# A change to a kernel

A Trainium2 kernel in raw Bass. Each change is traced through the code before it is run; then its result is given, and at the end why.

## The inputs

The reference program's inputs, by name, type and shape:

~~~text
L0_attn_h: float32 [2, 2048, 256]
L0_attn_gamma: float32 [256]
L0_attn_beta: float32 [256]
L0_attn_Wq: float32 [256, 1024]
L0_attn_bq: float32 [1024]
L0_attn_Wk: float32 [256, 1024]
L0_attn_bk: float32 [1024]
L0_attn_Wv: float32 [256, 1024]
L0_attn_bv: float32 [1024]
L0_attn_Wo: float32 [1024, 256]
L0_attn_bo: float32 [256]
L0_ffn_w_gate: int32 [768, 256]
L0_ffn_w_up: int32 [768, 256]
L0_ffn_w_down: int32 [256, 768]
~~~

## The kernel

This version passes the check below. Parts that the changes do not touch are left out, as marked.

~~~python
from contextlib import ExitStack
import concourse.bass as bass
from concourse import mybir
ALU = mybir.AluOpType
ACT = mybir.ActivationFunctionType
AX = mybir.AxisListType
F32 = mybir.dt.float32
F32R = mybir.dt.float32r
BF16 = mybir.dt.bfloat16
I32 = mybir.dt.int32
P = 128
BATCH, SEQ, DM = 2, 2048, 256
HEADS, DK = 16, 64
HALF = DK // 2
HID = 768
PAIRS = HEADS // 2
TT = SEQ // P
KC = DM // P
MC = HID // P
QKV = 3 * P
TG = 4
GROUPS = TT // TG
NB = 512
BLOCKS = SEQ // NB
OC = HEADS * DK // P
# ... lines 26 to 28 left out
MASKED = -1e30
UNITS = [(b, j, max(0, j - 4 * b) * P) for b in range(BLOCKS) for j in range(4 * b + 4)]
# ... lines 31 to 48 stand in the diff
        def sb(name, shape, dt):
            return ctx.enter_context(nc.sbuf_tensor(name, shape, dt))
        def sem(name):
            return ctx.enter_context(nc.semaphore(name))
        cos_sb = sb("cos_sb", [P, SEQ], F32)
        sin_sb = sb("sin_sb", [P, SEQ], F32)
# ... lines 55 to 58 left out
        ones_f = sb("ones_f", [P, DK], F32)
# ... lines 60 to 63 left out
        b_qk = sb("b_qk", [P, 2, 2], F32)
# ... lines 65 to 76 left out
        ln_inv = sb("ln_inv", [P, TG], F32)
        pause = sb("pause", [P, 1], F32)
        with ExitStack() as ctx_attn:
            def sba(name, shape, dt):
                return ctx_attn.enter_context(nc.sbuf_tensor(name, shape, dt))
            hn = sba("hn", [P, 2, KC, SEQ], F32R)
# ... lines 83 to 90 stand in the diff
            v1 = sba("v1", [P, TT, P], F32)
            aux = sba("aux", [P, NB], F32R)
            o_sum = sba("o_sum", [P, NB], F32)
            r_t = sba("r_t", [P, NB], F32)
            r_b = sba("r_b", [P, NB], F32)
            o_n = sba("o_n", [P, NB], F32)
# ... lines 97 to 104 stand in the diff
        wo_raw = sb("wo_raw", [P, OC * DM], F32)
        silu_g = [wo_raw[:, 512 * i:512 * (i + 1)] for i in range(2)]
        hid_f = [wo_raw[:, 512 * i:512 * (i + 1)] for i in range(2, 4)]
        wo_raw = wo_raw[:, :]
        wo_hl = split_sb("wo_hl", OC * DM)
        wg_raw = sb("wg_raw", [P, KC * HID], I32)[:, :]
        wu_raw = sb("wu_raw", [P, KC * HID], I32)[:, :]
        wd_raw = sb("wd_raw", [P, MC * DM], I32)[:, :]
        wg_hl = split_sb("wg_hl", KC * HID)
        wu_hl = split_sb("wu_hl", KC * HID)
# ... lines 115 to 134 stand in the diff
        z_ps = ctx.enter_context(nc.psum_tensor("z_ps", [P, TG * DM], F32))[:, :]
        gu_bank = [gu_ps[:, i, :] for i in range(4)]
# ... lines 137 to 148 left out
        a_lo = sem("a_lo")
        w_in = sem("w_in")
        b_in = sem("b_in")
        w_hi = sem("w_hi")
# ... lines 153 to 160 stand in the diff
        qk_lo = sem("qk_lo")
        v_proj = sem("v_proj")
        v_done = sem("v_done")
        m_scored = sem("m_scored")
        maxed = sem("maxed")
# ... lines 166 to 168 left out
        aux_done = sem("aux_done")
        scored = sem("scored")
        exped = sem("exped")
        summed = sem("summed")
        pv_done = sem("pv_done")
        o_out = sem("o_out")
        r_done = sem("r_done")
        r_turned = sem("r_turned")
# ... lines 177 to 210 left out
        FIRST, MIDDLE, LAST = "first", "middle", "last"
# ... lines 212 to 217 left out
        def group_units(g):
            return range(GU * g, GU * g + GU)
# ... lines 220 to 224 left out
        def _(sp):
# ... lines 226 to 248 left out
            with sp.Fori(0, BATCH) as b:
                def load_ffn(dst, src, k, done):
                    sp.dma_start(dst.rearrange("p (k n) -> p k n", k=k),
                                 src.rearrange("(k p) n -> p k n", p=P)).then_inc(done, 16)
# ... lines 253 to 258 left out
                                 .rearrange("a (t p) d -> p (a t) d", p=P)).then_inc(hg_in, 16)
                def store_out(rows):
# ... lines 261 to 272 stand in the diff
                    sp.dma_start(attn[bass.ds(b, 1), bass.ds(head_rows, P), blk * NB:(blk + 1) * NB]
                                 .rearrange("a p n -> (a p) n"), o_n[:, :]).then_inc(o_stored, 16)
# ... lines 275 to 299 stand in the diff
                sp.wait_ge(w_lo, split)
# ... lines 301 to 307 stand in the diff
                sp.wait_ge(o_stored, all_stored)
                load_o(0)
                with sp.Fori(0, GROUPS - 1) as g:
                    c = b * GROUPS + g
                    split_o, added = sp.snap(c * OC + OC), sp.snap(c + 1)
                    next_rows = sp.snap(g * (TG * P) + TG * P)
# ... lines 314 to 322 left out
                with sp.Fori(0, GROUPS - 1) as g:
                    done, rows = sp.snap(b * GROUPS + g + 2), sp.snap(g * (TG * P))
                    sp.wait_ge(tile_done, done)
# ... lines 326 to 329 left out
            sp.wait_ge(w_in, 48 * (BATCH * PAIRS + 1))
            sp.wait_ge(b_in, 32 * (BATCH * PAIRS + 1))
            sp.wait_ge(out_stored, 16 * BATCH * GROUPS + 16)
        @block.gpsimd
        def _(pool):
            pool.wait_ge(primed, 1)
            with pool.Fori(0, BATCH) as b:
# ... lines 337 to 359 stand in the diff
        def _(act):
            act.wait_ge(const_in, 16 * 8)
# ... lines 362 to 366 left out
            with act.Fori(0, BATCH) as b:
                def weights(n):
                    act.wait_ge(w_in, n * 48 + 48)
                    if n is not pair_0:
# ... lines 371 to 388 stand in the diff
                def evict_o(n, blk):
                    act.wait_ge(pv_done, n * NG + (BLOCK_ENDS[blk] + 1))
                    act.wait_ge(normed, n * BLOCKS + (blk + 1))
# ... lines 392 to 401 stand in the diff
                      .then_inc(exped, 1)
                def attn_hi(c, k, first):
                    act.wait_ge(o_in, c * 16 + 16)
                    if not first:
                        act.wait_ge(y_done, c)
                    nc.scalar.activation(o_t[0][:, 512 * k:512 * (k + 1)], o_raw[:, k, :], ACT.Copy).then_inc(c_hi, 1)
                def split_ffn(n):
# ... lines 409 to 413 left out
                    nc.scalar.activation(dst[0], raw, ACT.Copy).then_inc(cw_hi, 1)
                def pair(kind, it, par, pr):
# ... lines 416 to 433 stand in the diff
                act.wait_ge(out_stored, b * (16 * GROUPS) + 16)
                weights(pair_0)
                def affine(i):
                    g, k = i // KC, i % KC
                    act.wait_ge(a_turned, b * 8 + (i + 1))
                    if i >= 2:
                        act.wait_ge(a_lo, b * 8 + (i - 1))
                    nc.scalar.activation(hn_f[i % 2], a_bank[i % 2], ACT.Identity,
                                         bias=bet[:, k:k + 1], scale=gam[:, k:k + 1]).then_inc(a_affine, 1)
                    act.wait_ge(a_affine, b * 8 + (i + 1))
                    nc.scalar.activation(hn[:, 0, k, 512 * g:512 * (g + 1)], hn_f[i % 2], ACT.Copy)\
# ... lines 445 to 462 stand in the diff
                def root(n):
                    act.wait_ge(ln_eps, n + 1)
                    nc.scalar.activation(ln_dev[:, :], ln_mv[:, :, 1], ACT.Sqrt).then_inc(ln_std, 1)
                def ffn_hi(c, turns):
                    act.wait_ge(ln_rows, c * TG + TG)
                    nc.scalar.activation(x1_keep, x1_g, ACT.Copy).then_inc(x_kept, 1)
                    for k in range(KC):
                        act.wait_ge(x_turned, c * KC + (k + 1))
# ... lines 471 to 506 left out
        def _(dve):
# ... lines 508 to 539 left out
            with dve.Fori(0, BATCH) as b:
                def weights(n):
                    dve.wait_ge(w_hi, n + 1)
                    nc.vector.tensor_tensor(w_hl[:, 1, :, :], w_raw[:, :, :, :].rearrange("p k j n -> p k (j n)"),
                                            w_hl[:, 0, :, :].bitcast(F32), ALU.subtract).then_inc(w_lo, 1)
                def maximum(n, m):
                    t, c, w = MUNITS[m]
                    dve.wait_ge(m_scored, n * NM + (m + 1))
                    parts = t // TG + 1
                    dst = mc[:, t // TG, t % TG, :] if parts == 1 else mpart[:, t % 2, :, c]
                    nc.vector.tensor_reduce(dst, m_ps[:, :, 0:w], AX.X, ALU.max, negate=True).then_inc(maxed, 1)
                    if parts > 1 and c == parts - 1:
                        dve.wait_ge(maxed, n * NM + (m + 1))
                        nc.vector.tensor_reduce(mc[:, t // TG, t % TG, :], mpart[:, t % 2, :, 0:parts],
                                                AX.X, ALU.min).then_inc(m_rows, 1)
                def spread(n, blk, first=False):
                    if blk == 0:
                        dve.wait_ge(maxed, n * NM + TG)
                    else:
                        dve.wait_ge(m_rows, n * (TT - TG) + TG * blk)
                    if not first:
# ... lines 561 to 563 left out
                def values(n, c, par, i):
# ... lines 565 to 590 stand in the diff
                    dve.wait_ge(r_inv, n * BLOCKS + (blk + 1))
                    nc.vector.transpose(r_b[:, :], r_i[:, :].unsqueeze(2).broadcast_to([P, NB // 32, 32])).then_inc(r_back, 1)
                def divide(n, blk):
# ... lines 594 to 596 left out
                    nc.vector.tensor_tensor(o_n[:, :], o_sum[:, :], r_b[:, :], ALU.mult).then_inc(normed, 1)
# ... lines 598 to 606 left out
                def pair(kind, it, par, pr):
# ... lines 608 to 630 stand in the diff
                dve.wait_ge(out_stored, b * (16 * GROUPS) + 16)
                weights(n)
                def rest(i):
                    g, k = i // KC, i % KC
                    dve.wait_ge(a_hi, b * 8 + (i + 1))
                    nc.vector.tensor_tensor(hn[:, 1, k, 512 * g:512 * (g + 1)], hn_f[i % 2],
                                            hn[:, 0, k, 512 * g:512 * (g + 1)].bitcast(F32), ALU.subtract)\
# ... lines 638 to 671 stand in the diff
                    for t in range(TG):
                        nc.vector.bn_stats(ln_stat[:, t, :], x[:, t * DM:(t + 1) * DM]).then_inc(ln_stats, 1)
# ... lines 674 to 678 left out
                    nc.vector.tensor_scalar(ln_mv[:, :, 1], ln_mv[:, :, 1], EPS, None, ALU.add).then_inc(ln_eps, 1)
# ... lines 680 to 682 left out
                    for t in range(TG):
                        nc.vector.tensor_scalar(x[:, t * DM:(t + 1) * DM], x[:, t * DM:(t + 1) * DM],
                                                ln_mv[:, t, 0:1], ln_inv[:, t:t + 1],
                                                ALU.subtract, ALU.mult).then_inc(rows_done, 1)
                def add_residual(c, first):
                    dve.wait_ge(hg_in, c * 16 + 16)
                    dve.wait_ge(y_done, c + 1)
                    if not first:
                        dve.wait_ge(x_kept, c)
                        dve.wait_ge(x_turned, c * KC)
# ... lines 693 to 765 left out
        def _(pe):
            def product(dst, lhs, rhs, first=True, last=True):
                nc.tensor.matmul(dst, lhs[0], rhs[0], start=first, stop=False)
                nc.tensor.matmul(dst, lhs[1], rhs[0], start=False, stop=False)
                return nc.tensor.matmul(dst, lhs[0], rhs[1], start=False, stop=last)
# ... lines 771 to 773 left out
            with pe.Fori(0, BATCH) as b:
                def turn_input(i):
                    g, k = i // KC, i % KC
# ... lines 777 to 780 left out
                    for j in range(TG):
# ... lines 782 to 796 stand in the diff
                        for k in range(KC):
                            last = product(v_bank[i][:, t * P:(t + 1) * P], [hn[:, x, k, here] for x in range(2)],
                                           [w_hl[:, x, k, 2 * P:3 * P] for x in range(2)],
                                           first=(k == 0), last=(k == KC - 1))
                    last.then_inc(v_proj, 1)
# ... lines 802 to 808 stand in the diff
                        last = nc.tensor.matmul(m_ps[:, a, 0:w], qk[par][rows, 0, q], qk[par][rows, 1, k],
                                                start=True, stop=not diag)
                    if diag:
                        for x in range(2):
                            for a, rows in enumerate(halves):
                                last = nc.tensor.matmul(m_ps[:, a, w - P + DK * x:w - P + DK * (x + 1)],
                                                        mask_b[rows, 2 + x, :], id_b[rows, :], start=False, stop=x == 1)
                    last.then_inc(m_scored, 1)
                def scores(kind, it, par, u):
                    blk, j, q0 = UNITS[u]
                    if kind is not FIRST or u >= 2:
# ... lines 820 to 826 stand in the diff
                    diag = j >= 4 * blk
                    for a, rows in enumerate(halves):
                        nc.tensor.matmul(dst[a], qk[par][rows, 1, k], qk[par][rows, 0, q], start=True, stop=False)
                    for a, rows in enumerate(halves):
                        nc.tensor.matmul(dst[a], qk[par][rows, 1, k], qk[par][rows, 2, q], start=False, stop=False)
                    for a, rows in enumerate(halves):
                        nc.tensor.matmul(dst[a], qk[par][rows, 3, k], qk[par][rows, 0, q], start=False, stop=False)
                    for a, rows in enumerate(halves):
                        last = nc.tensor.matmul(dst[a], ones_r[rows, :], aux[rows, q0:NB], start=False, stop=not diag)
                    if diag:
                        for x in range(2):
                            for a, rows in enumerate(halves):
                                last = nc.tensor.matmul(s_ps[:, two + a, q0 + DK * x:q0 + DK * (x + 1)],
                                                        mask_b[rows, x, :], id_b[rows, :], start=False, stop=x == 1)
                    last.then_inc(scored, 1)
                def turn_maxima(n, blk):
                    pe.wait_ge(mz_done, n * BLOCKS + (blk + 1))
                    for t in range(TG):
                        last = nc.tensor.transpose(x_ps[:, t * P:(t + 1) * P], mz[:, t, :], id_f[:, :])
                    last.then_inc(m_turned, 1)
                def weigh(kind, it, par, g):
                    for u in group_units(g):
                        blk, j, q0 = UNITS[u]
                        n = 4 * blk + 4
                        pe.wait_ge(exped, it * NU + (u + 1))
                        if j == 0:
                            pe.wait_ge(v_done, it * BLOCKS + (blk + 1))
                            if blk > 0 or kind is not FIRST:
                                pe.wait_ge(o_out, it * BLOCKS + blk)
                        for a, rows in enumerate(halves):
                            last = nc.tensor.matmul(o_ps[rows, q0:NB], v[par][:, j, rows], pt[:, u % SLOTS, a, q0:NB],
# ... lines 858 to 949 stand in the diff
                weigh(LAST, last_pair, 1, NG - 1)
                pe.wait_ge(r_turned, last_pair * BLOCKS + 3)
                sums(last_pair, BLOCKS - 1)
                def project_out(c, t0, t1):
                    for t in range(t0, t1):
                        for k in range(OC):
                            last = product(y_ps[:, t * DM:(t + 1) * DM],
                                           [x[:, 512 * k + t * P:512 * k + (t + 1) * P] for x in o_t],
                                           [x[:, k * DM:(k + 1) * DM] for x in wo_hl],
                                           first=(k == 0), last=(k == OC - 1))
                    if t1 == TG:
                        last.then_inc(y_done, 1)
                def turn_x1(c):
                    pe.wait_ge(ln_rows, c * TG + TG)
                    for k in range(KC):
# ... lines 965 to 967 left out
                        last.then_inc(x_turned, 1)
# ... lines 969 to 1047 left out
~~~

## The check

Each version is built for the chip and then run in the instruction-level simulator with its race detector on. The run must end, and the outputs must be finite and agree with the reference within bounds. A version can fail by a data race, a semaphore race, a deadlock, NaN or inf, wrong values, a read of memory that it has not written, or a refusal by the build. The simulator fills memory that was never written with NaN and refuses most reads of bytes that still belong to an earlier tile. The race detector takes semaphore waits and drains, with what follows from them, as order. Queue order serves between TensorE's matmuls and transposes, except in the row-tile case below; on another engine it does not order a compute instruction's write after an earlier compute instruction's read, whatever the distance. It also counts as data races, when nothing orders them, two engines on one PSUM bank and 32-partition quadrant, reads included; two matmuls from different row tiles of one tiling mode into one bank and quadrant; and two Pool instructions in which different Q7 cores both read or both write the same 16 partitions, the cores being counted from each operand's start partition. A wait on an engine's compute instruction covers its earlier compute instructions. Most reads of SBUF or PSUM bytes last written under another tensor's name are refused, padding included.

## Change 1, to the kernel above

~~~diff
--- before.py
+++ after.py
@@ -31,18 +31,21 @@
 NU = len(UNITS)
 MUNITS = [(t, c, min(NB, (t + 1) * P - c * NB)) for t in range(TT) for c in range(t // 4 + 1)]
 NM = len(MUNITS)
-GU = 4
+GU = 2
 NG = NU // GU
 AHEAD = 16
-SLOTS = 2 * GU
+SLOTS = 5
 def units_to(b):
     return sum(4 * a + 4 for a in range(b))
+XUSE = {0: "R3", 1: "M1", 2: "R0", 3: "Q0", 4: "K0", 5: "M2", 6: "R1", 7: "Q1", 8: "K1", 9: "V0", 10: "Q2", 11: "M3",
+        12: "R2", 13: "K2", 14: "V1", 15: "Q3", 16: "V2", 17: "K3", 18: "V3", 19: "M0"}
+SUMMED = {g: int(x[1]) for g, x in XUSE.items() if x[0] == "R"}
+TURN_M = {g: int(x[1]) for g, x in XUSE.items() if x[0] == "M"}
+PIECE = {g: (int(x[1]), "QK".index(x[0])) for g, x in XUSE.items() if x[0] in "QK"}
+VALUES = {g: int(x[1]) for g, x in XUSE.items() if x[0] == "V"}
+EVICTED = {(g + 1) % NG: blk for g, blk in SUMMED.items()}
 BLOCK_ENDS = [(units_to(b + 1) - 1) // GU for b in range(BLOCKS)]
-TURN_M = {0: 1, 2: 2, 5: 3, 9: 0}
-CHUNK = {2: 0, 4: 1, 6: 2, 8: 3}
-SUMMED = {1: 0, 3: 1, 6: 2, 0: 3}
-EVICTED = {2: 0, 4: 1, 7: 2, 1: 3}
-FFN_SPLIT = {5: 0, 6: 1, 7: 2, 8: 3}
+FFN_SPLIT = {9: 0, 11: 1, 13: 2, 15: 3}
 def postln_block_kernel(nc, h, gamma, beta, wqkv, bqk, bv, wo, bo, wgate_t, wup_t, wdown_t,
                         cos, sin, ident, masks, attn, out):
     with ExitStack() as ctx:
@@ -83,8 +86,9 @@
             qk0 = sba("qk0", [P, 4, SEQ], F32R)
             v0 = sba("v0", [P, TT, P], F32)
             w_hl = sba("w_hl", [P, 2, KC, QKV], F32R)
-            qr0 = sba("qr0", [P, 2, NB], F32)
-            rot0 = sba("rot0", [P, 2, NB], F32)
+            qr = sba("qr", [P, 2, NB], F32)
+            rot = sba("rot", [P, 2, NB], F32)
+            qc = sba("qc", [P, 2, 2, NB], F32)
             pt = sba("pt", [P, SLOTS, 2, NB], F32)
             acc = sba("acc", [P, 2, 2, NB], F32)
             qk1 = sba("qk1", [P, 4, SEQ], F32R)
@@ -97,8 +101,6 @@
         qk, v = [qk0, qk1], [v0, v1]
         h_all = pt[:, 0:4, :, :].rearrange("p s a n -> p (s a n)").rearrange("p (t d) -> p t d", t=TT)
         hn_f = [acc[:, i, 0, :] for i in range(2)]
-        qr = [qr0[:, :, :], pt[:, 4, :, :]]
-        rot = [rot0[:, :, :], pt[:, 5, :, :]]
         def split_sb(name, n):
             t = sb(name, [P, 2, n], F32R)
             return [t[:, 0, :], t[:, 1, :]]
@@ -115,20 +117,19 @@
         wd_hl = split_sb("wd_hl", MC * DM)
         h_g = sb("h_g", [P, TG * DM], F32)[:, :]
         x1_keep = sb("x1_keep", [P, TG * DM], F32)[:, :]
+        x1_g = sb("x1_g", [P, TG * DM], F32)[:, :]
+        out_g = sb("out_g", [P, TG * DM], F32)[:, :]
         o_raw = sb("o_raw", [P, OC, 512], F32)
         o_t = split_sb("o_t", OC * 512)
         x1_t = split_sb("x1_t", KC * 512)
         hid_t = split_sb("hid_t", MC * 512)
-        x1_g = sb("x1_g", [P, TG * DM], F32)[:, :]
-        out_g = sb("out_g", [P, TG * DM], F32)[:, :]
         with ExitStack() as ctx_ps:
             s_ps = ctx_ps.enter_context(nc.psum_tensor("s_ps", [P, 4, NB], F32))
             m_ps = ctx_ps.enter_context(nc.psum_tensor("m_ps", [P, 2, NB], F32))
             o_ps = ctx_ps.enter_context(nc.psum_tensor("o_ps", [P, NB], F32))
             x_ps = ctx_ps.enter_context(nc.psum_tensor("x_ps", [P, NB], F32))
-        q_bank = [m_ps[:, 0, :], s_ps[:, 0, :]]
-        k_bank = [m_ps[:, 1, :], s_ps[:, 1, :]]
-        v_bank = [x_ps[:, :], s_ps[:, 2, :]]
+        qk_bank = [[m_ps[:, 0, :], m_ps[:, 1, :]], [s_ps[:, 0, :], s_ps[:, 1, :]], [x_ps[:, :], x_ps[:, :]]]
+        v_bank = [x_ps[:, :], s_ps[:, 2, :], x_ps[:, :]]
         a_bank = [s_ps[:, 3, :], o_ps[:, :]]
         gu_ps = ctx.enter_context(nc.psum_tensor("gu_ps", [P, 4, 512], F32))
         y_ps = ctx.enter_context(nc.psum_tensor("y_ps", [P, TG * DM], F32))[:, :]
@@ -153,8 +154,8 @@
         w_lo = sem("w_lo")
         qk_proj = sem("qk_proj")
         qk_raw = sem("qk_raw")
-        rot_in = sem("rot_in")
-        rot_first = [sem(f"rot_first{i}") for i in range(2)]
+        rot_in = [[sem(f"rot_in{a}{i}") for i in range(2)] for a in range(2)]
+        cos_done = sem("cos_done")
         rope_mul = sem("rope_mul")
         roped = sem("roped")
         qk_hi = sem("qk_hi")
@@ -261,12 +262,12 @@
                     sp.dma_start(out[bass.ds(b, 1), bass.ds(rows, TG * P), :]
                                  .rearrange("a (t p) d -> p (a t) d", p=P),
                                  out_g.rearrange("p (t d) -> p t d", t=TG)).then_inc(out_stored, 16)
-                def swap_halves(n, c, i, swapped):
-                    done = sp.snap((n * BLOCKS + c) * 2 + 2)
+                def swap_halves(n, c, a):
+                    done = sp.snap((n * BLOCKS + c) * 2 + (a + 1))
                     sp.wait_ge(qk_raw, done)
                     for p in range(0, P, HALF):
                         q = p + HALF if p % DK == 0 else p - HALF
-                        sp.dma_start(rot[i][p:p + HALF, :, :], qr[i][q:q + HALF, :, :]).then_inc(swapped, 16)
+                        sp.dma_start(rot[p:p + HALF, a, :], qr[q:q + HALF, a, :]).then_inc(rot_in[a][c % 2], 16)
                 def store_attn(it, head_rows, blk):
                     done = sp.snap(it * BLOCKS + (blk + 2))
                     sp.wait_ge(normed, done)
@@ -275,25 +276,26 @@
                 def pair(kind, it, par, pr):
                     rows = sp.snap(pr * P)
                     for g in range(NG):
-                        if g == 0 and kind is not LAST:
+                        if g == 2 and kind is not LAST:
                             split, coming, cols = sp.snap(it + 2), sp.snap(pr + 2), sp.snap(pr * P + 2 * P)
                             sp.wait_ge(w_lo, split)
                             load_w(cols)
                             load_b(coming, cols, par)
+                        if g in PIECE and kind is not LAST:
+                            swap_halves(it + 1, *PIECE[g])
                         if g == 1 and kind is not FIRST:
                             store_attn(it - 1, sp.snap(pr * P - P), BLOCKS - 1)
                         if g == 1 and kind is LAST:
                             turned, split = sp.snap(it * NG), sp.snap(it * BLOCKS + BLOCKS)
+                            halves_split = sp.snap(it * (2 * BLOCKS) + 2 * BLOCKS)
                             sp.wait_ge(pv_done, turned)
-                            sp.wait_ge(qk_lo, split)
+                            sp.wait_ge(qk_lo, halves_split)
                             sp.wait_ge(v_done, split)
                             load_ffn(wo_raw, wo, OC, wo_in)
                             load_ffn(wg_raw, wgate_t, KC, cw_in)
                             load_ffn(wu_raw, wup_t, KC, cw_in)
                             load_ffn(wd_raw, wdown_t, MC, cw_in)
                             load_h(0)
-                        if g in CHUNK and kind is not LAST:
-                            swap_halves(it + 1, CHUNK[g], 0, rot_in)
                         if g in EVICTED and g != 1:
                             store_attn(it, rows, EVICTED[g])
                 split = sp.snap(b * PAIRS + 1)
@@ -301,7 +303,8 @@
                 load_w(P)
                 load_b(1, P, 1)
                 for c in range(BLOCKS):
-                    swap_halves(b * PAIRS, c, c % 2, rot_first[c % 2])
+                    for a in range(2):
+                        swap_halves(b * PAIRS, c, a)
                 each_pair(sp, pair, b)
                 store_attn(b * PAIRS + (PAIRS - 1), (PAIRS - 1) * P, BLOCKS - 1)
                 all_stored = sp.snap(b * (16 * BLOCKS * PAIRS) + (16 * BLOCKS * PAIRS + 16))
@@ -337,23 +340,23 @@
                 def pair(kind, it, par, pr):
                     for u in range(NU):
                         blk, j, q0 = UNITS[u]
-                        sums = acc[:, blk % 2, :, q0:NB]
-                        probs = pt[:, u % SLOTS, :, q0:NB]
                         if j == 0 and blk > 0:
                             continue
                         pool.wait_ge(exped, it * NU + (u + 1))
                         if j <= 1 and (kind is not FIRST or blk >= 2):
                             pool.wait_ge(r_done, it * BLOCKS + (blk - 1))
-                        if j == 0:
-                            nc.gpsimd.tensor_tensor(acc[:, 0, :, 0:P], probs[:, :, 0:P],
-                                                    ones_f[:, 0:1].unsqueeze(1).broadcast_to([P, 2, P]), ALU.mult)\
-                              .then_inc(summed, 1)
-                        elif j == 1:
-                            nc.gpsimd.tensor_tensor(sums, pt[:, (u - 1) % SLOTS, :, q0:NB], probs, ALU.add)\
-                              .then_inc(summed, 2 if blk > 0 else 1)
-                        else:
-                            pool.wait_ge(summed, it * NU + u)
-                            nc.gpsimd.tensor_tensor(sums, sums, probs, ALU.add).then_inc(summed, 1)
+                        for a in range(2):
+                            sums = acc[:, blk % 2, a, q0:NB]
+                            probs = pt[:, u % SLOTS, a, q0:NB]
+                            if j == 0:
+                                nc.gpsimd.tensor_tensor(acc[:, 0, a, 0:P], probs[:, 0:P],
+                                                        ones_f[:, 0:1].broadcast_to([P, P]), ALU.mult).then_inc(summed, 1)
+                            elif j == 1:
+                                nc.gpsimd.tensor_tensor(sums, pt[:, (u - 1) % SLOTS, a, q0:NB], probs, ALU.add)\
+                                  .then_inc(summed, 3 if blk > 0 and a == 1 else 1)
+                            else:
+                                pool.wait_ge(summed, it * (2 * NU) + (2 * u + a - 1))
+                                nc.gpsimd.tensor_tensor(sums, sums, probs, ALU.add).then_inc(summed, 1)
                 pool.wait_ge(out_stored, b * (16 * GROUPS) + 16)
                 each_pair(pool, pair, b)
         @block.scalar
@@ -371,18 +374,18 @@
                         act.wait_ge(v_proj, n * BLOCKS)
                     nc.scalar.activation(w_hl[:, 0, :, :], w_raw[:, :, :, :].rearrange("p k j n -> p k (j n)"), ACT.Copy)\
                       .then_inc(w_hi, 1)
-                def chunk_raw(n, c, par, i, free=True):
-                    if c == 0:
+                def piece_raw(n, c, a, par, i, first=False):
+                    if c == 0 and a == 0:
                         act.wait_ge(b_in, n * 32 + 32)
-                    if free:
-                        act.wait_ge(qk_lo, n * BLOCKS + (c if i == 0 and free is True else c - 1))
-                    for a, bank in ((0, q_bank[i]), (1, k_bank[i])):
-                        act.wait_ge(qk_proj, (n * BLOCKS + c) * 2 + (a + 1))
-                        nc.scalar.activation(qr[i][:, a, :], bank, ACT.Identity, bias=b_qk[:, par, a:a + 1])\
-                          .then_inc(qk_raw, 1)
-                def chunk_hi(n, c, par, i):
-                    act.wait_ge(roped, n * BLOCKS + (c + 1))
-                    nc.scalar.activation(qk[par][:, 0:2, NB * c:NB * (c + 1)], qr[i], ACT.Copy).then_inc(qk_hi, 1)
+                    if not first:
+                        act.wait_ge(roped, n * (2 * BLOCKS) + (2 * c + a - 1))
+                    act.wait_ge(qk_proj, n * (2 * BLOCKS) + (2 * c + a + 1))
+                    nc.scalar.activation(qr[:, a, :], qk_bank[i][a], ACT.Identity, bias=b_qk[:, par, a:a + 1])\
+                      .then_inc(qk_raw, 1)
+                def piece_hi(n, c, a, par):
+                    act.wait_ge(roped, n * (2 * BLOCKS) + (2 * c + a + 1))
+                    nc.scalar.activation(qk[par][:, a, NB * c:NB * (c + 1)], qc[:, c % 2, a, :], ACT.Copy)\
+                      .then_inc(qk_hi, 1)
                 def shifts(n, blk):
                     act.wait_ge(m_turned, n * BLOCKS + (blk + 1))
                     nc.scalar.activation(aux[:, :], x_ps[:, :], ACT.Copy).then_inc(aux_done, 1)
@@ -392,10 +395,9 @@
                     nc.scalar.activation(o_sum[:, :], o_ps[:, :], ACT.Copy).then_inc(o_out, 1)
                 def exp_unit(kind, it, u):
                     blk, j, q0 = UNITS[u]
-                    if u % GU == 0 and (kind is not FIRST or u >= SLOTS):
-                        act.wait_ge(pv_done, it * NG + (u // GU - 1))
                     if kind is not FIRST or u >= SLOTS:
-                        act.wait_ge(summed, it * NU + (u - SLOTS + 1))
+                        act.wait_ge(pv_done, it * NG + ((u - SLOTS) // GU + 1))
+                        act.wait_ge(summed, it * (2 * NU) + 2 * (u - SLOTS + 1))
                     act.wait_ge(scored, it * NU + (u + 1))
                     two = 2 * (u % 2)
                     nc.scalar.activation(pt[:, u % SLOTS, :, q0:NB], s_ps[:, two:two + 2, q0:NB], ACT.Exp, scale=SCALE)\
@@ -416,18 +418,16 @@
                     for g in range(NG):
                         if g in EVICTED and (g != 1 or kind is not FIRST):
                             evict_o(it - 1 if g == 1 else it, EVICTED[g])
-                        if kind is FIRST and g == 1:
-                            act.wait_ge(qk_lo, it * BLOCKS + BLOCKS)
+                        if g - 2 in PIECE and kind is not LAST:
+                            piece_hi(it + 1, *PIECE[g - 2], 1 - par)
                         for u in group_units(g):
                             exp_unit(kind, it, u)
-                        if g - 1 in CHUNK and kind is not LAST:
-                            chunk_hi(it + 1, CHUNK[g - 1], 1 - par, 0)
                         if g == 0 and kind is not LAST:
                             weights(it + 1)
                         if g in TURN_M and (g != NG - 1 or kind is not LAST):
                             shifts(it + 1 if g == NG - 1 else it, TURN_M[g])
-                        if g in CHUNK and kind is not LAST:
-                            chunk_raw(it + 1, CHUNK[g], 1 - par, 0)
+                        if g in PIECE and kind is not LAST:
+                            piece_raw(it + 1, *PIECE[g], 1 - par, 2)
                         if g in FFN_SPLIT and kind is LAST:
                             split_ffn(FFN_SPLIT[g])
                 pair_0 = b * PAIRS
@@ -445,18 +445,25 @@
                       .then_inc(a_hi, 1)
                 for i in range(4):
                     affine(i)
-                chunk_raw(pair_0, 0, 0, 0, free=None)
+                for a in range(2):
+                    piece_raw(pair_0, 0, a, 0, 0, first=True)
                 affine(4)
                 affine(5)
-                chunk_raw(pair_0, 1, 0, 1, free=None)
+                for a in range(2):
+                    piece_raw(pair_0, 1, a, 0, 1)
                 affine(6)
                 affine(7)
-                chunk_hi(pair_0, 0, 0, 0)
-                chunk_raw(pair_0, 2, 0, 0, free="even")
-                chunk_hi(pair_0, 1, 0, 1)
-                chunk_raw(pair_0, 3, 0, 1)
-                chunk_hi(pair_0, 2, 0, 0)
-                chunk_hi(pair_0, 3, 0, 1)
+                for a in range(2):
+                    piece_hi(pair_0, 0, a, 0)
+                for a in range(2):
+                    piece_raw(pair_0, 2, a, 0, 0)
+                for a in range(2):
+                    piece_hi(pair_0, 1, a, 0)
+                for a in range(2):
+                    piece_raw(pair_0, 3, a, 0, 1)
+                for c in (2, 3):
+                    for a in range(2):
+                        piece_hi(pair_0, c, a, 0)
                 shifts(pair_0, 0)
                 each_pair(act, pair, b)
                 evict_o(b * PAIRS + (PAIRS - 1), BLOCKS - 1)
@@ -565,26 +572,33 @@
                     dve.wait_ge(v_proj, n * BLOCKS + (c + 1))
                     if c == 0:
                         dve.wait_ge(b_in, n * 32 + 32)
+                    if c == 0 and i == 2:
+                        dve.wait_ge(pv_done, n * NG - NG)
                     nc.vector.tensor_tensor(v[par][:, TG * c:TG * (c + 1), :],
                                             v_bank[i].rearrange("p (t n) -> p t n", t=TG),
                                             b_v[:, par, :].unsqueeze(1).broadcast_to([P, TG, P]), ALU.add)\
                       .then_inc(v_done, 1)
-                def rope(n, c, i):
+                def cosine(n, c, a, par, i):
+                    dve.wait_ge(qk_raw, n * (2 * BLOCKS) + (2 * c + a + 1))
+                    nc.vector.scalar_tensor_tensor(qc[:, c % 2, a, :], qk_bank[i][a], b_qk[:, par, a:a + 1],
+                                                   cos_sb[:, NB * c:NB * (c + 1)], ALU.add, ALU.mult).then_inc(cos_done, 1)
+                def sine(n, c, a):
+                    i = 2 * c + a
+                    dve.wait_ge(rot_in[a][c % 2], n * (BLOCKS * 32) + 64 * (c // 2 + 1))
+                    nc.vector.tensor_tensor(rot[:, a, :], rot[:, a, :], sin_sb[:, NB * c:NB * (c + 1)], ALU.mult)\
+                      .then_inc(rope_mul, 1)
+                    dve.wait_ge(rope_mul, n * (2 * BLOCKS) + (i + 1))
+                    dve.wait_ge(cos_done, n * (2 * BLOCKS) + (i + 1))
+                    nc.vector.tensor_tensor(qc[:, c % 2, a, :], qc[:, c % 2, a, :], rot[:, a, :], ALU.add).then_inc(roped, 1)
+                def piece_lo(n, c, a, par):
                     here = slice(NB * c, NB * (c + 1))
-                    nc.vector.tensor_tensor(rot[i], rot[i], sin_sb[:, here].unsqueeze(1).broadcast_to([P, 2, NB]),
-                                            ALU.mult).then_inc(rope_mul, 1)
-                    nc.vector.tensor_tensor(qr[i], qr[i], cos_sb[:, here].unsqueeze(1).broadcast_to([P, 2, NB]),
-                                            ALU.mult).then_inc(rope_mul, 1)
-                    dve.wait_ge(rope_mul, (n * BLOCKS + c) * 2 + 2)
-                    nc.vector.tensor_tensor(qr[i], qr[i], rot[i], ALU.add).then_inc(roped, 1)
-                def chunk_lo(n, c, par, i):
-                    here = slice(NB * c, NB * (c + 1))
-                    dve.wait_ge(qk_hi, n * BLOCKS + (c + 1))
-                    nc.vector.tensor_tensor(qk[par][:, 2:4, here], qr[i], qk[par][:, 0:2, here].bitcast(F32),
+                    dve.wait_ge(qk_hi, n * (2 * BLOCKS) + (2 * c + a + 1))
+                    nc.vector.tensor_tensor(qk[par][:, 2 + a, here], qc[:, c % 2, a, :], qk[par][:, a, here].bitcast(F32),
                                             ALU.subtract).then_inc(qk_lo, 1)
-                def invert(n, blk):
+                def turn_sums(n, blk):
                     dve.wait_ge(r_done, n * BLOCKS + (blk + 1))
                     nc.vector.transpose(r_t[:, :], x_ps[:, :]).then_inc(r_turned, 1)
+                def invert(n, blk):
                     dve.wait_ge(r_turned, n * BLOCKS + (blk + 1))
                     nc.vector.reciprocal(r_i[:, :], r_t[:, :].rearrange("p (c i) -> p c i", i=32)[:, :, 0])\
                       .then_inc(r_inv, 1)
@@ -608,23 +622,24 @@
                     for g in range(NG):
                         ended = EVICTED.get(g) if g != 1 or kind is not FIRST else None
                         if ended is not None:
-                            invert(it - 1 if g == 1 else it, ended)
+                            turn_sums(it - 1 if g == 1 else it, ended)
+                        if g - 1 in PIECE and kind is not LAST:
+                            cosine(it + 1, *PIECE[g - 1], 1 - par, 2)
+                        if g - 1 in VALUES and kind is not LAST:
+                            values(it + 1, VALUES[g - 1], 1 - par, 2)
                         for m in group_maxima(kind, g):
                             maximum(it, m) if m < NM else maximum(it + 1, m - NM)
                         if g in TURN_M and (g != NG - 1 or kind is not LAST):
                             spread(it + 1 if g == NG - 1 else it, TURN_M[g])
+                        if g == 1 and kind is not LAST:
+                            weights(it + 1)
+                        if g - 1 in PIECE and kind is not LAST:
+                            sine(it + 1, *PIECE[g - 1])
                         if ended is not None:
+                            invert(it - 1 if g == 1 else it, ended)
                             divide(it - 1 if g == 1 else it, ended)
-                        if g - 1 in CHUNK and kind is not LAST:
-                            chunk_lo(it + 1, CHUNK[g - 1], 1 - par, 0)
-                        if g == 0 and kind is not LAST:
-                            weights(it + 1)
-                        if g in CHUNK and kind is not LAST:
-                            if g == 2 and kind is not FIRST:
-                                dve.wait_ge(pv_done, it * NG)
-                            values(it + 1, CHUNK[g], 1 - par, 0)
-                            dve.wait_ge(rot_in, ((b * (PAIRS - 1) + pr) * BLOCKS + (CHUNK[g] + 1)) * 64)
-                            rope(it + 1, CHUNK[g], 0)
+                        if g - 2 in PIECE and kind is not LAST:
+                            piece_lo(it + 1, *PIECE[g - 2], 1 - par)
                         if g in FFN_SPLIT and kind is LAST:
                             split_ffn(FFN_SPLIT[g])
                 n = b * PAIRS
@@ -638,34 +653,36 @@
                       .then_inc(a_lo, 1)
                 for i in range(4):
                     rest(i)
-                values(n, 0, 0, 0)
+                def turned(c):
+                    for a in range(2):
+                        cosine(n, c, a, 0, c % 2)
+                    values(n, c, 0, c % 2)
+                    for a in range(2):
+                        sine(n, c, a)
+                def remainders(c):
+                    for a in range(2):
+                        piece_lo(n, c, a, 0)
+                turned(0)
                 rest(4)
                 rest(5)
-                dve.wait_ge(rot_first[0], b * 128 + 64)
-                rope(n, 0, 0)
-                values(n, 1, 0, 1)
+                turned(1)
                 rest(6)
                 rest(7)
-                chunk_lo(n, 0, 0, 0)
-                dve.wait_ge(rot_first[1], b * 128 + 64)
-                rope(n, 1, 1)
+                remainders(0)
                 for m in range(TG):
                     maximum(n, m)
-                values(n, 2, 0, 0)
-                chunk_lo(n, 1, 0, 1)
-                dve.wait_ge(rot_first[0], b * 128 + 128)
-                rope(n, 2, 0)
+                turned(2)
+                remainders(1)
                 for m in range(TG, 3 * TG):
                     maximum(n, m)
-                values(n, 3, 0, 1)
-                chunk_lo(n, 2, 0, 0)
-                dve.wait_ge(rot_first[1], b * 128 + 128)
-                rope(n, 3, 1)
+                turned(3)
+                remainders(2)
                 for m in range(3 * TG, AHEAD):
                     maximum(n, m)
                 spread(n, 0, first=True)
-                chunk_lo(n, 3, 0, 1)
+                remainders(3)
                 each_pair(dve, pair, b)
+                turn_sums(b * PAIRS + (PAIRS - 1), BLOCKS - 1)
                 invert(b * PAIRS + (PAIRS - 1), BLOCKS - 1)
                 divide(b * PAIRS + (PAIRS - 1), BLOCKS - 1)
                 def norm(x, n, rows_done):
@@ -782,15 +799,14 @@
                         last = nc.tensor.transpose(a_bank[i % 2][:, j * P:(j + 1) * P],
                                                    h_all[:, TG * g + j, k * P:(k + 1) * P], id_f[:, :])
                     last.then_inc(a_turned, 1)
-                def project_qk(n, c, i):
+                def project(n, c, a, i):
                     here = slice(NB * c, NB * (c + 1))
-                    if c == 0:
+                    if c == 0 and a == 0:
                         pe.wait_ge(w_lo, n + 1)
-                    for a, bank in ((0, q_bank[i]), (1, k_bank[i])):
-                        for k in range(KC):
-                            last = product(bank, [w_hl[:, x, k, a * P:(a + 1) * P] for x in range(2)],
-                                           [hn[:, x, k, here] for x in range(2)], first=(k == 0), last=(k == KC - 1))
-                        last.then_inc(qk_proj, 1)
+                    for k in range(KC):
+                        last = product(qk_bank[i][a], [w_hl[:, x, k, a * P:(a + 1) * P] for x in range(2)],
+                                       [hn[:, x, k, here] for x in range(2)], first=(k == 0), last=(k == KC - 1))
+                    last.then_inc(qk_proj, 1)
                 def project_v(n, c, i):
                     for t in range(TG):
                         here = slice(NB * c + P * t, NB * c + P * (t + 1))
@@ -802,7 +818,7 @@
                 def maxima(n, par, m):
                     t, c, w = MUNITS[m]
                     if c == 0 and t % TG == 0:
-                        pe.wait_ge(qk_hi, n * BLOCKS + (t // TG + 1))
+                        pe.wait_ge(qk_hi, n * (2 * BLOCKS) + 2 * (t // TG + 1))
                     diag = c == t // TG
                     q, k = slice(t * P, (t + 1) * P), slice(NB * c, NB * c + w)
                     for a, rows in enumerate(halves):
@@ -820,7 +836,7 @@
                         pe.wait_ge(exped, it * NU + (u - 1))
                     if j == 0:
                         pe.wait_ge(aux_done, it * BLOCKS + (blk + 1))
-                        pe.wait_ge(qk_lo, it * BLOCKS + (blk + 1))
+                        pe.wait_ge(qk_lo, it * (2 * BLOCKS) + 2 * (blk + 1))
                     q, k = slice(NB * blk + q0, NB * (blk + 1)), slice(j * P, (j + 1) * P)
                     two = 2 * (u % 2)
                     dst = [s_ps[:, two + a, q0:NB] for a in range(2)]
@@ -858,92 +874,88 @@
                                                     start=(j == 0), stop=(j == n - 1), skip_group_check=True)
                     last.then_inc(pv_done, 1)
                 def sums(it, blk):
-                    pe.wait_ge(summed, it * NU + units_to(blk + 1))
+                    pe.wait_ge(summed, it * (2 * NU) + 2 * units_to(blk + 1))
                     for a, rows in enumerate(halves):
                         last = nc.tensor.matmul(x_ps[rows, :], ones_f[:, :], acc[:, blk % 2, a, :], start=True, stop=True)
                     last.then_inc(r_done, 1)
                 def pair(kind, it, par, pr):
                     nxt = kind is not LAST
+                    def shared_free(g):
+                        for before in range(g - 1, -2, -1):
+                            x = XUSE[before % NG]
+                            n, i = (it if before >= 0 else it - 1), int(x[1])
+                            if x[0] in "QKV" and nxt:
+                                if x[0] == "V":
+                                    pe.wait_ge(v_done, n * BLOCKS + (BLOCKS + i + 1))
+                                else:
+                                    pe.wait_ge(cos_done, n * (2 * BLOCKS) + (2 * BLOCKS + 2 * i + "QK".index(x[0]) + 1))
+                                return
+                            if x[0] == "M":
+                                own = n if before % NG < NG - 1 else n + 1
+                                pe.wait_ge(aux_done, own * BLOCKS + (i + 1))
+                                return
+                            if x[0] == "R" and (before > 0 or kind is not FIRST):
+                                own = n if before > 0 else n - 1
+                                pe.wait_ge(r_turned, own * BLOCKS + (i + 1))
+                                return
                     for g in range(NG):
                         ms = group_maxima(kind, g)
-                        for i, u in enumerate(group_units(g)):
-                            scores(kind, it, par, u)
-                            for m in ms[i:i + 1]:
-                                pe.wait_ge(maxed, it * NM + m)
-                                if i == 0 and g - 1 in CHUNK and nxt:
-                                    pe.wait_ge(qk_raw, (it * BLOCKS + (BLOCKS + CHUNK[g - 1])) * 2 + 2)
-                                maxima(it, par, m) if m < NM else maxima(it + 1, 1 - par, m - NM)
+                        us = group_units(g)
+                        for i in range(GU):
+                            if i == 0 and len(ms) > 0:
+                                pe.wait_ge(maxed, it * NM + ms[0])
+                                maxima(it, par, ms[0]) if ms[0] < NM else maxima(it + 1, 1 - par, ms[0] - NM)
+                            scores(kind, it, par, us[i])
+                        if len(ms) > 0:
+                            pe.wait_ge(maxed, it * NM + ms[1])
+                            maxima(it, par, ms[1]) if ms[1] < NM else maxima(it + 1, 1 - par, ms[1] - NM)
                         if g in TURN_M and (g != NG - 1 or nxt):
-                            if g == 2:
-                                pe.wait_ge(r_turned, it * BLOCKS + 1)
-                            elif g == 5 and nxt:
-                                pe.wait_ge(v_done, it * BLOCKS + (BLOCKS + 2))
-                            elif g == 5:
-                                pe.wait_ge(r_turned, it * BLOCKS + 2)
-                            elif g == 9:
-                                pe.wait_ge(v_done, it * BLOCKS + (BLOCKS + 4))
+                            shared_free(g)
                             turn_maxima(it + 1 if g == NG - 1 else it, TURN_M[g])
-                        if g in CHUNK and nxt:
-                            c = CHUNK[g]
-                            pe.wait_ge(maxed, it * NM + (ms[-1] + 1))
-                            project_qk(it + 1, c, 0)
-                            if c == 0 or c == 2:
-                                pe.wait_ge(aux_done, it * BLOCKS + (3 if c == 0 else 4))
-                            else:
-                                pe.wait_ge(r_turned, it * BLOCKS + (2 if c == 1 else 3))
-                            project_v(it + 1, c, 0)
+                        if g in PIECE and nxt:
+                            shared_free(g)
+                            project(it + 1, *PIECE[g], 2)
+                        if g in VALUES and nxt:
+                            shared_free(g)
+                            project_v(it + 1, VALUES[g], 2)
                         if g > 0:
                             weigh(kind, it, par, g - 1)
                         elif kind is not FIRST:
                             weigh(kind, it - 1, 1 - par, NG - 1)
                         if g in SUMMED and (g > 0 or kind is not FIRST):
-                            blk = SUMMED[g]
-                            if blk == 3:
-                                pe.wait_ge(aux_done, it * BLOCKS + 2)
-                            elif blk == 0 and kind is not FIRST:
-                                pe.wait_ge(r_turned, it * BLOCKS)
-                            elif blk == 0:
-                                pe.wait_ge(aux_done, it * BLOCKS + 2)
-                            elif nxt:
-                                pe.wait_ge(v_done, it * BLOCKS + (BLOCKS + (1 if blk == 1 else 3)))
-                            else:
-                                pe.wait_ge(aux_done, it * BLOCKS + (3 if blk == 1 else 4))
-                            sums(it - 1 if g == 0 else it, blk)
+                            shared_free(g)
+                            sums(it - 1 if g == 0 else it, SUMMED[g])
                 pe.wait_ge(out_stored, b * (16 * GROUPS) + 16)
                 n = b * PAIRS
                 for i in range(4):
                     turn_input(i)
-                pe.wait_ge(a_lo, b * 8 + 2)
-                project_qk(n, 0, 0)
-                project_v(n, 0, 0)
+                def project_chunk(c):
+                    pe.wait_ge(a_lo, b * 8 + 2 * (c + 1))
+                    if c >= 2:
+                        pe.wait_ge(cos_done, n * (2 * BLOCKS) + 2 * (c - 1))
+                        pe.wait_ge(v_done, n * BLOCKS + (c - 1))
+                    for a in range(2):
+                        project(n, c, a, c % 2)
+                    project_v(n, c, c % 2)
+                project_chunk(0)
                 turn_input(4)
                 turn_input(5)
-                pe.wait_ge(a_lo, b * 8 + 4)
-                project_qk(n, 1, 1)
-                project_v(n, 1, 1)
+                project_chunk(1)
                 turn_input(6)
                 turn_input(7)
-                pe.wait_ge(a_lo, b * 8 + 6)
-                pe.wait_ge(qk_raw, n * (2 * BLOCKS) + 2)
-                pe.wait_ge(v_done, n * BLOCKS + 1)
-                project_qk(n, 2, 0)
-                project_v(n, 2, 0)
-                pe.wait_ge(qk_raw, n * (2 * BLOCKS) + 6)
+                project_chunk(2)
+                pe.wait_ge(cos_done, n * (2 * BLOCKS) + 6)
                 for m in range(TG):
                     if m > 0:
                         pe.wait_ge(maxed, n * NM + m)
                     maxima(n, 0, m)
-                pe.wait_ge(a_lo, b * 8 + 8)
-                pe.wait_ge(qk_raw, n * (2 * BLOCKS) + 4)
-                pe.wait_ge(v_done, n * BLOCKS + 2)
-                project_qk(n, 3, 1)
-                project_v(n, 3, 1)
+                project_chunk(3)
                 for m in range(TG, AHEAD):
                     pe.wait_ge(maxed, n * NM + m)
                     maxima(n, 0, m)
                 pe.wait_ge(v_done, n * BLOCKS + 3)
                 turn_maxima(n, 0)
-                pe.wait_ge(qk_raw, n * (2 * BLOCKS) + 8)
+                pe.wait_ge(cos_done, n * (2 * BLOCKS) + 8)
                 pe.wait_ge(v_done, n * BLOCKS + 4)
                 each_pair(pe, pair, b)
                 last_pair = b * PAIRS + (PAIRS - 1)
~~~

### Trace

1. Hunks in order.
   - Constants: GU 4→2, so NG = 40/2 = 20; SLOTS 8→5; XUSE and tables derived from it; FFN_SPLIT.
   - SBUF: qr0/rot0 become single qr/rot; qc is new; pt shrinks. The qr/rot aliases into pt slots 4 and 5 go. x1_g and out_g are declared earlier.
   - PSUM aliases: qk_bank and v_bank get a third entry on x_ps.
   - Semaphores: rot_in becomes a 2x2 list, rot_first goes, cos_done is new.
   - SP: swap_halves per (c, a); load_w moves to g == 2; prologue swaps.
   - Pool: sums split per head, summed counted 2 per unit.
   - ScalarE: chunk_raw/chunk_hi become piece_raw/piece_hi; exp_unit waits; pair and prologue order.
   - VectorE: rope becomes cosine and sine; piece_lo, turn_sums, invert; pair and prologue order.
   - PE: project per piece, shared_free over x_ps, pair order, prologue waits on cos_done instead of qk_raw.

2. Tables. units_to gives 4, 12, 24, 40, so BLOCK_ENDS = 1, 5, 11, 19. SUMMED = {0:3, 2:0, 6:1, 12:2}. PE weighs g-1 at g, so sums(0) at g=2 follows weigh(1), and sums(3) at g=0 follows weigh(19). TURN_M has blocks 1, 2, 3 at g = 1, 5, 11, ahead of first scores at g = 2, 6, 12. These agree.

3. Space and aliases. pt loses 3 slots of 4 KiB; qc adds 2·2·512·4 = 8 KiB; qr and rot replace equals. The attention region falls by 4 KiB. h_all needs pt[:, 0:4], and SLOTS is 5. Moving x1_g and out_g keeps the tail's total. No space fault appears.

4. Operands. cosine is a VectorE `scalar_tensor_tensor` with one tensor from PSUM, a [P,1] scalar and cos_sb in SBUF. The Trainium skill's PSUM page allows one PSUM tensor input and does not count pointer scalars. All start at partition 0. Legal.

5. Does ScalarE collide with VectorE on a projected bank? cosine first runs `dve.wait_ge(qk_raw, n * (2 * BLOCKS) + (2 * c + a + 1))`, and qk_raw comes from the activation that reads that same bank. Ordered. A PE wait on cos_done therefore covers both readers.

6. Is single-buffered qr overwritten under its swap DMA? piece_raw for (1,0) waits `roped` at 2·1+0-1 = 1, the roped of (0,0). sine had waited rot_in[0][0] at 64, four DMAs of 16, so the reads are over. For the next pair's (0,0) the count is n·8-1, that of (3,0). Right. rot's refill follows qk_raw, hence that same roped. Each rot_in semaphore gains 128 per pair, matching `n * (BLOCKS * 32)`.

7. exp_unit slot waits: unit 5 waits pv_done (5-5)//2+1 = 1 and summed 2·(5-5+1) = 2; unit 0 of a later pair waits it·20-2, group 17 of the pair before, which holds unit 35. Pool j == 0 is skipped for blk > 0, and `3 if blk > 0 and a == 1` restores the 2-per-unit total. Consistent.

8. x_ps in the steady pair. At g=3, Q0 finds R0 before it and waits r_turned; VectorE runs turn_sums first in g=3. At g=4, K0 waits cos_done of Q0, which VectorE does at the start of g=4 after ScalarE's piece_raw in g=3. FIRST at g=1 skips R3 and takes M0's aux_done. LAST skips pieces and finds R or M. No cycle seen there.

9. Prologue, batch 0, n = 0, PE stream:
   - turn_input 0..3, project_chunk(0), turn_input 4, 5, project_chunk(1), turn_input 6, 7.
   - project_chunk(2): waits a_lo 6, cos_done 2·(2-1) = 2, v_done 1.
   - `pe.wait_ge(cos_done, n * (2 * BLOCKS) + 6)`, that is 6.
   - then maxima(0, 0, 0..3), whose last matmuls increment m_scored.

   The wait protects m_ps, because chunk 2 uses qk_bank[0], the two m_ps banks. Six means both cosines of chunk 2 have run.

10. VectorE stream beside it:
   - rest 0..3, turned(0): cosine twice, cos_done = 2.
   - rest 4, 5, turned(1): cosine twice, cos_done = 4.
   - rest 6, 7, remainders(0).
   - `for m in range(TG): maximum(n, m)`.
   - only then turned(2), whose cosines bring cos_done to 5 and 6.

   maximum(0, 0) does `dve.wait_ge(m_scored, n * NM + (m + 1))`, that is m_scored ≥ 1.

11. Can m_scored reach 1 without the PE passing cos_done 6? In the printed code its increment is `last.then_inc(m_scored, 1)` in maxima, and the first prologue maxima stands behind the cos_done wait on the PE's in-order stream. project_chunk increments only qk_proj and v_proj. Nothing printed primes it, and maximum's m+1 against the PE's `maxed, n * NM + m` counts both from zero.

12. Can cos_done reach 6 earlier? It is incremented only in cosine, on VectorE. The calls before maximum(0, 0) are for chunks 0 and 1, four in all. cos_done is new in this diff, and no hunk shows a priming increment. So PE waits for 6 at value 4, and VectorE waits for m_scored 1 at value 0.

13. Why did the earlier version avoid it? There PE waited `qk_raw, n * (2 * BLOCKS) + 6`, incremented by ScalarE in chunk_raw for chunk 2, which needed no maximum. The bank's last reader has moved to VectorE, while VectorE still has maximum 0..3 ahead of chunk 2's reads.

14. Do both streams get as far as that? ScalarE after affine 7 does piece_hi(0), piece_raw(2) (roped 3 and 4, from turned(1)), then piece_hi(1). Chunk 1 needs a_lo 4, from rest 0..3. affine 6 needs a_lo 5, from rest(4) after turned(0). turned(0) and turned(1) need swaps that SP issues in the same c, a order. All are met, and no unordered access was found before the stop. qk_hi reaches at least 2, so it is not what holds the PE.

15. Remaining prologue waits, briefly: project_chunk(3) wants cos_done 4, and maxima 4 onwards follow it; VectorE has turned(2) before maximum 4. These would fit. The first wait alone closes a cycle.

16. Finding: PE at cos_done ≥ 6 and VectorE at m_scored ≥ 1 wait on each other in the first batch, on every schedule, before any pair starts. Steps 3 to 8 gave nothing that comes earlier. The forecast is a hang.

Verdict before the run: it deadlocks (chance of passing: 3 in 100).

### Result

The version deadlocked.

~~~text
DeadlockException: Deadlock detected!
simulate(): machine quiescent with 8 timeline(s) still parked — deadlock:
  Core 0: DVE waits for PE, PE waits for DVE.
  The program has branches, so an instruction said to be still to come may never run.
  Core 0: DVE is stuck at I-4782 (TensorReduce, kernel.py:557): m_scored (Sem133) is 0 and must be >= 1. PE I-7139 (Matmult, kernel.py:830) would add 1, but comes 6 instructions after I-7133, where PE is stuck; 159 more instructions would add to it.
  Core 0: PE is stuck at I-7133 (EventSemaphore, just before kernel.py:825): cos_done (Sem126) is 4 and must be >= 6. DVE I-4705 (TensorScalarPtr, kernel.py:583) adds 1 on each pass of its loop, and DVE is stuck in that loop at I-4782; 31 more instructions would add to it.
  Core 0: PL is stuck at I-750 (TensorTensor, kernel.py:352): exped (Sem140) is 0 and must be >= 1. ACT I-2485 (Activation, kernel.py:403) would add 1, but comes 12 instructions after I-2458, where ACT is stuck; 159 more instructions would add to it.
  Core 0: SP is stuck at I-146 (DMACopy, kernel.py:270): qk_raw (Sem121) is 6 and must be >= 7. ACT I-2395 (Activation, kernel.py:383) adds 1 on each pass of its loop, and ACT is stuck in that loop at I-2458; 31 more instructions would add to it.
  Core 0: ACT is stuck at I-2458 (RegisterAlu, just before kernel.py:383): roped (Sem128) is 4 and must be >= 5. DVE I-4729 (TensorTensor, kernel.py:592) adds 1 on each pass of its loop, and DVE is stuc
~~~

## Trying a fix

Steps 9 to 12 and 16 found this cycle: PE I-7133 is the `cos_done` wait, 4 of 6, and DVE I-4782 is `maximum(0, 0)`, with `m_scored` 0 of 1. The cosines of `turned(2)` must run before the first maxima; PE's wait must stay to protect `m_ps`.

~~~diff
--- before.py
+++ after.py
@@ -670,7 +670,8 @@
                 rest(7)
                 remainders(0)
+                dve.wait_ge(qk_lo, n * (2 * BLOCKS) + 2)
+                turned(2)
                 for m in range(TG):
                     maximum(n, m)
-                turned(2)
                 remainders(1)
                 for m in range(TG, 3 * TG):
~~~

Chunk 2's projections need only `cos_done` 2, `v_done` 1 and `a_lo` 6, so its cosines can reach 6 before any maximum. The move removes the maxima that separated piece_lo's reads of `qc` slot 0 from chunk 2's overwrite; the added `qk_lo` wait for two orders them. Chunk 3 keeps maxima between. The steady pairs never ran, so a hidden race or hang there remains the main risk, with the left-out lines. Chance of passing: 77 in 100.

The patched version failed with a data race.

~~~text
RaceCondition: Single-core race (core 0)
WRITE(pt) without proper synchronization with prior op READ(pt) which is Pool instruction #8, but this WRITE is only synchronized with Pool instructions through #7.
Prior Instruction I-755 :  PL TensorTensor wait:S[exped]>=R[Pool_tmp_752] out=[dt.float32@acc_set+128:[[2048, 128], [1, 384]]] in=[dt.float32@pt_set+128:[[5120, 128], [1, 384]], dt.float32@pt_set+1152:[[5120, 128], [1, 384]]] op=AluOpType.add  update:S[summed]++1
Current Instruction I-2528 : ACT Activation wait:S[scored]>=R[Activation_tmp_2525] out=[dt.float32@pt_set:[[5120, 128], [1, 1024]]] in=[dt.float32@s_ps_set+1024:[[2048, 128], [1, 1024]], 0, 0.125, 0] func=ActivationFunctionType.Exp  update:S[exped]++1
~~~

### A second try, on top of the first

The first try cured the deadlock; the run now reaches the pairs and shows a race that the hang hid. ACT I-2528 writes all of `pt` slot 0, which is unit 5's exponential. Pool I-755, instruction #8, reads slot 0 from column 128 with slot 1: unit 1's sum for head 0, through `(u - 1) % SLOTS`. Unit 5 waits for `summed` 2*(5-5+1) = 2, unit 0's two heads only, hence #7. The change's SLOTS = 5 and its wait bring this about; step 7 overlooked the second reader. Unit 5 needs 4, both heads of unit 1. Later blocks skip j = 0, and their j = 1 sum moves the count from 2s to 2s+1 to 2s+4 for start unit s, so 2s+2 already covers both heads. Only u == SLOTS is short, in every pair.

~~~diff
--- before.py
+++ after.py
@@ -398,5 +398,5 @@
                     if kind is not FIRST or u >= SLOTS:
                         act.wait_ge(pv_done, it * NG + ((u - SLOTS) // GU + 1))
-                        act.wait_ge(summed, it * (2 * NU) + 2 * (u - SLOTS + 1))
+                        act.wait_ge(summed, it * (2 * NU) + 2 * (u - SLOTS + (2 if u == SLOTS else 1)))
                     act.wait_ge(scored, it * NU + (u + 1))
                     two = 2 * (u % 2)
~~~

Count 4 follows both heads of unit 1, so slot 0 has no Pool reader left when unit 5 is written. Unit 1's sums need only `exped` of unit 2's predecessor and, after the first pair, an earlier `r_done`, neither behind unit 5, so no cycle arises. Space and totals stay as they were. The untested steady pairs, with their shared bank and single `qr`, may still hide another race. Chance of passing: 78 in 100.

The patched version passed the check.

The runs bear out both faults: the first patch ended the hang, and the raised wait ended the shown race. The two patches together cure both, though neither was run on a chip. No run left out the `qk_lo` wait, but the check's rule asks for it: no other wait before chunk 2's cosines is on anything that follows `piece_lo`'s reads of `qc` slot 0. By the code, moving the two cosines of `turned(2)` alone would also end the cycle, since only they add to `cos_done`; no run tried that.

## Why change 1 failed

The first fault's rule comes from the code: each engine has one in-order stream, and each wait's increment lies behind the other's wait. Before the change, ScalarE's `qk_raw` stood in that place and needed no maximum.

The second fault's rule is that a slot may be refilled only after its last reader. The check takes waits and drains, with what follows from them, as order between engines. Before the change, the first refill of slot 0 was covered through `scored`, since PE ran block 0's `sums` ahead of that unit's `scores`; with five slots the refill comes earlier than those sums.

A chip would hang on the first fault too: the Trainium skill's page on debugging hangs names unsatisfiable semaphore waits as a usual cause.

The trace in hindsight. Steps 9 to 12 decided the first run, and its message confirms them.

Step 7 is false in "Consistent." The totals agree, but the count that it gives for unit 5 is reached by unit 0's two multiplies, while unit 1's adds still read slot 0 through `pt[:, (u - 1) % SLOTS, a, q0:NB]`. Step 16 is right that nothing comes before the hang, but this fault lay behind it. The second run showed this race, and the patched version, whose wait also covers unit 1, passed.

The first result settles step 14: both streams reach the stop.

To carry over. When a bank's last reader moves to another engine and a wait is retargeted to it, check that the new reader's stream reaches that increment before any wait on what the waiter does next. When slots shrink, check each slot's last reader as well as the semaphore totals.
